# A change to a kernel

A Trainium2 kernel in raw Bass. Each change is traced through the code before it is run; then its result is given, and at the end why.

## The inputs

From the reference program:

~~~python
kernel_name = 'mk_perceiver_d2_seqx_r2_5acb4f'
~~~

The reference program's inputs, by name, type and shape:

~~~text
x: float32 [32, 32, 512]
ctx_1024: float32 [32, 257, 512]
L0_xattn_Wq: float32 [512, 512]
L0_xattn_bq: float32 [512]
L0_xattn_Wk: float32 [512, 512]
L0_xattn_bk: float32 [512]
L0_xattn_Wv: float32 [512, 512]
L0_xattn_bv: float32 [512]
L0_xattn_Wo: float32 [512, 512]
L0_xattn_bo: float32 [512]
L0_attn_Wq: float32 [512, 512]
L0_attn_Wk: float32 [512, 512]
L0_attn_Wv: float32 [512, 512]
L0_attn_gate_w: float32 [512, 512]
L0_attn_gate_b: float32 [512]
L0_attn_p_w: float32 [512, 512]
L0_attn_p_b: float32 [512]
L0_attn_out_w: float32 [512, 512]
L0_attn_out_b: float32 [512]
L0_attn_clock_w: float32 [512, 16]
L0_attn_clock_b: float32 [16]
L0_attn_ln1_g: float32 [512]
L0_attn_ln1_b: float32 [512]
L0_attn_ln2_g: float32 [512]
L0_attn_ln2_b: float32 [512]
L0_attn_mlp_w1: float32 [512, 2048]
L0_attn_mlp_b1: float32 [2048]
L0_attn_mlp_w2: float32 [2048, 512]
L0_attn_mlp_b2: float32 [512]
L0_ffn_Wg: float32 [512, 2048]
L0_ffn_bg: float32 [2048]
L0_ffn_Wu: float32 [512, 2048]
L0_ffn_bu: float32 [2048]
L0_ffn_Wd: float32 [2048, 512]
L0_ffn_bd: float32 [512]
L0_ffn_Wq: float32 [512, 512]
L0_ffn_keys: float32 [4, 64, 2, 64]
L0_ffn_down_embed: float32 [2048, 512]
L0_ffn_up_embed: float32 [2048, 512]
L1_xattn_ln_g: float32 [512]
L1_xattn_ln_b: float32 [512]
L1_xattn_Wq: float32 [512, 1024]
L1_xattn_Wkv: float32 [512, 2048]
L1_xattn_Wm: float32 [512, 1024]
L1_xattn_Wo: float32 [1024, 512]
L1_xattn_bo: float32 [512]
L1_attn_A: float32 [128]
L1_attn_Wb: float32 [512, 128]
L1_attn_bb: float32 [128]
L1_attn_Wc: float32 [128, 512]
L1_attn_bc: float32 [512]
L1_attn_Wd: float32 [512, 512]
L1_attn_bd: float32 [512]
L1_attn_Wdelta: float32 [512, 128]
L1_attn_bdelta: float32 [128]
L1_ffn_fast_b: float32 [16, 16]
L1_ffn_w_fc: float32 [2048, 512]
L1_ffn_w_proj: float32 [512, 2048]
L1_ffn_u: float32 [2048, 16]
L1_ffn_v: float32 [16, 512]
L1_ffn_gate: float32 []
~~~

## The kernel

This version passes the check below. Parts that the changes do not touch are left out, as marked.

~~~python
import numpy as np
import concourse.bass as bass
from concourse import mybir
from contextlib import ExitStack
B, L, D = 32, 32, 512
N = B * L
M = 257
KT_ = D // 128
TT = N // 128
C2 = N // 512
F = 2048
NQ = F // 512
TOPK = int(2 * np.log(L))
NKEYS, NEXP, PH = 64, 2048, 4
HD1, H1 = 64, 16
INNER = HD1 * H1
# ... lines 17 to 19 left out
PAIRS = B // 2
GROUPS = [(w, half) for w in ("dk", "dv", "dq") for half in range(2)]
# ... lines 22 to 58 left out
TABLE_AT, at = {}, 0
# ... lines 60 to 68 left out
COLUMN_AT, at = {}, 0
# ... lines 70 to 73 left out
def perceiver(nc, dram, out):
# ... lines 75 to 80 left out
    with ctx:
        def sb(name, shape, dt=f32):
            return ctx.enter_context(nc.sbuf_tensor(name, shape, dt))
        def sem(name):
            return ctx.enter_context(nc.semaphore(name))
        consts = sb("consts", [128, TABLE_COLS])
        cols = sb("cols", [128, COLUMN_COLS])
        def tab(name, rows=128):
            a, n = TABLE_AT[name]
            return consts[0:rows, a:a + n]
# ... lines 91 to 95 left out
        moments = sb("moments", [128, 96])
        scales = sb("scales", [128, 80])
        f32r = mybir.dt.float32r
        last_high, last_low = sb("last_high", [128, 4, 32], f32r), sb("last_low", [128, 4, 32], f32r)
        last_raw = tab("rot").rearrange("p (k b) -> p k b", k=4)
# ... lines 101 to 106 stand in the diff
            def shared(name, shape):
                return until_last.enter_context(nc.sbuf_tensor(name, shape, f32))
            Y = shared("Y", [128, 4, N])
            XN = shared("XN", [128, 4, N])
            H = shared("H", [128, 2, 4, N])
            arena = shared("arena", [128, 6, 4, 512])
            RN = 18048
            R = shared("R", [128, RN])
        def over(n):
            until_last.enter_context(nc.sbuf_tensor(f"skip{len(skips)}", [128, n], f32))
            skips.append(n)
        skips = []
        with ExitStack() as until_last:
            def part(name, shape):
                return until_last.enter_context(nc.sbuf_tensor(name, shape, f32r))
            y_low = part("y_low", [128, 4, N])
            y_high = part("y_high", [128, 4, N])
# ... lines 124 to 128 left out
        with ExitStack() as until_last:
            def shared_r(name, shape):
                return until_last.enter_context(nc.sbuf_tensor(name, shape, f32r))
# ... lines 132 to 152 left out
        with ExitStack() as until_last:
            def rounded_part(name, shape):
                return until_last.enter_context(nc.sbuf_tensor(name, shape, f32r))
# ... lines 156 to 163 left out
        with ExitStack() as until_last:
            def small_ints(name, shape):
                return until_last.enter_context(nc.sbuf_tensor(name, shape, mybir.dt.bfloat16))
# ... lines 167 to 171 left out
        with ExitStack() as until_last:
            over(28672 + 4608)
            count_tab = small_ints("count_tab", [128, TT, NQ * 4 * PH * 2])
            over(1024)
            rank_tab = small_ints("rank_tab", [128, TT, PH * NKEYS * 2])
# ... lines 177 to 182 left out
        def region(spec, base=R, limit=RN):
            got, at = {}, 0
            for name, shape in spec:
                n = int(np.prod(shape))
                ap = base[:, at:at + n]
                if len(shape) == 2:
                    ap = ap.rearrange("p (a b) -> p a b", a=shape[0])
                elif len(shape) == 3:
                    ap = ap.rearrange("p (a b c) -> p a b c", a=shape[0], b=shape[1])
                got[name] = ap
                at += n
            assert at <= limit, (at, limit)
            return got
        banks = [ctx.enter_context(nc.psum_tensor(f"bank{i}", [128, 512], f32)) for i in range(8)]
        act_bank_full, act_bank_free = sem("act_bank_full"), sem("act_bank_free")
        dve_bank_full, dve_bank_free = sem("dve_bank_full"), sem("dve_bank_free")
# ... lines 199 to 204 left out
        values_turned, values_full = sem("values_turned"), sem("values_full")
# ... lines 206 to 212 left out
        a_std, a_var = sem("a_std"), sem("a_var")
        cx_ready, top_ready, topexp_ready = sem("cx_ready"), sem("top_ready"), sem("topexp_ready")
        w_ready, w_stored, m_loaded, mt_ready, m_zero = (sem("w_ready"), sem("w_stored"), sem("m_loaded"),
                                                         sem("mt_ready"), sem("m_zero"))
        n_var, n_std = sem("n_var"), sem("n_std")
# ... lines 218 to 224 stand in the diff
            "e_a", "e_sp", "e_cum", "e_exp", "e_hh", "e_wd", "e_wdb", "f_abs", "f_rs", "f_round", "f_tern",
            "f_vhi", "f_vlo", "f_yhi", "f_hi", "f_q", "f_lo", "f_zhi", "n_plain")}
        class Units:
            def __init__(self, banks):
                self.banks, self.at, self.n = banks, {}, 0
# ... lines 230 to 234 left out
        UA, UV = Units(banks[0:4]), Units(banks[4:8])
        loads, slot_of, load_no, uses = [], {}, {}, [0] * 6
# ... lines 237 to 246 left out
        def rows4(w, r0=0, c0=0, nc_=512):
            return dram[w][r0:r0 + 512, c0:c0 + nc_].rearrange("(k p) n -> p k n", p=128)
        for n_, w in (("aq", "L0_xattn_Wq"), ("ak", "L0_xattn_Wk"), ("av", "L0_xattn_Wv"), ("ao", "L0_xattn_Wo"),
                      ("bv", "L0_attn_Wv"), ("bq", "L0_attn_Wq"), ("bk", "L0_attn_Wk"), ("bg", "L0_attn_gate_w"),
                      ("bp", "L0_attn_p_w"), ("bo", "L0_attn_out_w")):
# ... lines 252 to 284 left out
        for g_, (w, half) in enumerate(GROUPS):
            plan((w, half), rows4(PROJ[w][0], 0, PROJ[w][1] + 512 * half), g_ % 2)
        for half in range(2):
# ... lines 288 to 297 left out
        xtm, ctm = XN[:, :, :].rearrange("p a b -> p (a b)").rearrange("p (t d) -> p t d", t=8), \
            Y[:, :, :].rearrange("p a b -> p (a b)").rearrange("p (t d) -> p t d", t=8)
        ctxT32 = Y
        VA = H[:, 0].rearrange("p a b -> p (a b)").rearrange("p (t d) -> p t d", t=8)
        first_keys = R[:, 16896:17408]
        def first_high_of(i):
            return first_high[:, i] if i < 2 else late_high[:, i - 2]
        NS = region([("st", (TT, 6)), ("mv", (TT, 2)), ("std", (1, TT)), ("std1", (1, TT)), ("ratio", (1, TT)), ("warm", (1, 1))],
# ... lines 306 to 318 stand in the diff
        RD = region([("vtail", (2, 1024)), ("pt", (4, 512))], base=R2, limit=4096)
        RD["vt"] = Y[:, :, :].rearrange("p b (a n) -> p b a n", a=4)
        kts = [R[:, 5152 * i:5152 * i + 5152].rearrange("p (o i m) -> p o i m", o=8, i=2) for i in range(2)]
        last_rows = R[:, 9248:10272]
        RDm = region([("m256", (8, 32))], base=R[:, 14400:15592], limit=1192)
        RDa = region([("p", (4, 612)), ("k", (2, 8, 64))], base=arena[:, 2:4, :, :].rearrange("p s a b -> p (s a b)"), limit=4096)
        XNf = XN[:, :, :].rearrange("p a b -> p (a b)")
        RDx = region([("o", (8, CT)), ("q", (2, 8, 64)), ("ptail", (1, 512)), ("aot", (2, 256))], base=XNf, limit=4096)
# ... lines 327 to 385 left out
        def normed(eng, l, c):
            eng.wait_ge(act_bank_free, UA.at[("feat", l, c, 3)] + 1)
        def b1_order(j):
            return [(o, c) for c in range(C2) for o in range(4)] if j == 0 else [(o, c) for o in range(4) for c in range(C2)]
        def ch(c):
            return slice(512 * c, 512 * c + 512)
        def cs(cc):
            return slice(CT * cc, CT * cc + CT)
        def tl(t):
            return slice(128 * t, 128 * t + 128)
        block = ctx.enter_context(nc.Block())
        @block.tensor
        def _(pe):
            stage = [0]
            mm = nc.tensor.matmul
# ... lines 401 to 405 left out
            def open_act(key):
                u = UA.new(key)
                if u >= 4:
                    pe.wait_ge(act_bank_free, u - 3)
                return UA.banks[u % 4]
            def open_dve(key):
                u = UV.new(key)
                if u >= 4:
                    pe.wait_ge(dve_bank_free, u - 3)
                return UV.banks[u % 4]
            def on_act(key):
                pe.wait_ge(act_bank_free, UA.at[key] + 1)
# ... lines 418 to 425 left out
            def linear(bank, w, cols_, x, xc, more=False):
                for k in range(4):
                    last = mm(bank, w[:, k, cols_], x[:, k, xc], start=(k == 0), stop=(k == 3 and not more))
                return last
# ... lines 430 to 435 left out
            def features(l, c, key="feat"):
                if c:
                    on_dve(("lt", l, 7))
                else:
                    on_act(("lt", l, 3))
                for k in range(4):
                    b = open_act((key, l, c, k))
                    for i in range(4):
                        last = nc.tensor.transpose(b[:, tl(i)], LNS[l]["z"](4 * c + i)[:, tl(k)], tab("ident"))
                    last.then_inc(act_bank_full, 1)
# ... lines 446 to 460 left out
                pe.wait_ge(S["a_xn"] if t % 2 else xn_tile, t // 2 + 1)
# ... lines 462 to 599 left out
            def values(o):
                for u in range(4):
                    if u in (2, 3) and o < 2:
                        project_half("bp", o + 2, u - 2)
                    elif u in (2, 3) and o == 2:
                        first_sums(u - 2, 1, 2)
                    elif u and o == 3:
                        first_sums(u - 1, 0, 3)
                    on_act(("s", o, 3))
                    b = open_dve(("pv", o, u))
                    for t in range(2):
                        tt = 2 * u + t
                        for h in range(4):
                            for i in range(4):
                                r = slice(32 * i, 32 * i + 32)
                                last = mm(b[r, 33 * (4 * t + h):33 * (4 * t + h) + 33], RB["p"][r, h, 32 * tt:32 * tt + 32],
                                          RB["v"][r, tt, 4 * o + h, :], start=True, stop=True, tile_position=(32 * i, 32 * i))
                    last.then_inc(dve_bank_full, 1)
# ... lines 618 to 683 left out
            def split_linear(b, name, o, high, low, c, new=False):
                n = piece_no[(name, o)]
                pe.wait_ge(S["w_low"], n + 1)
                for k in range(4):
                    if new:
                        pe.wait_ge(S["x_low"], 4 * c + k + 1)
# ... lines 690 to 693 left out
            def down(name, j, ready, first, then=None):
                for c in range(C2):
                    pe.wait_ge(ready, first + 8 * j + (4 * c + 4 if (name, j) == ("b2", 0) else 7 + c))
                    for o in range(4):
                        b = open_dve((name, j, c, o))
                        split_linear(b, (name, j), o, hid_high, hid_low, c).then_inc(dve_bank_full, 1)
                        if c == C2 - 1:
                            piece_used[piece_no[((name, j), o)]] = (dve_bank_full, UV.n)
# ... lines 702 to 713 stand in the diff
            features(2, 0)
# ... lines 715 to 736 stand in the diff
                        b = open_act(("cg", j, o, c))
                        split_linear(b, ("cg", j), o, y_high, y_low, c).then_inc(act_bank_full, 1)
                        b = open_dve(("cu", j, o, c))
                        split_linear(b, ("cu", j), o, y_high, y_low, c).then_inc(dve_bank_full, 1)
                    piece_used[piece_no[(("cg", j), o)]] = (act_bank_full, UA.n)
                    piece_used[piece_no[(("cu", j), o)]] = (dve_bank_full, UV.n)
                down("cd", j, S["h_low"], 32)
            released["pieces"] = (dve_bank_full, UV.n)
            pe.wait_ge(S["c_y"], 4 * C2)
            STEPS, LEAD, LAG = TT * NQ, 3, 5
            def factors_in(n):
# ... lines 748 to 751 left out
                linear(b[:, :], W(("ce", j)), tl(t % 4), Y, ch(t // 4)).then_inc(act_bank_full, 1)
                if t == TT - 1:
                    free_after_act(("ce", j))
            def factor_rows(n):
                j, t = n // TT, n % TT
                pe.wait_ge(S["c_p"], n + 1)
# ... lines 758 to 761 left out
            def factors_out(n):
# ... lines 763 to 774 left out
                else:
                    linear(b[:, :], W(("cf", j)), tl(t % 4), SJ[j % 3], ch(t // 4)).then_inc(dve_bank_full, 1)
# ... lines 777 to 812 left out
                    last = nc.tensor.transpose(b[:, 32 * o:32 * o + 32], last_rows[0:32, tl(o)], tab("ident", 32)[:, 0:32])
                last.then_inc(act_bank_full, 1)
            def projections():
                for g_, (w, half) in enumerate(GROUPS):
# ... lines 817 to 828 left out
                    for c in range(C2):
                        if g_ == 0:
                            pe.wait_ge(S["d_xlo"], c + 1)
                        for o in range(4):
                            n = 4 * g_ + o
                            pe.wait_ge(S["d_plo"], n + 1)
                            b = open_act((w, half, o, c))
                            for k in range(4):
                                wh, wl = high[:, o, k, :], low[:, o, k, :]
                                for i, (w_, x_) in enumerate(((wh, dx_high), (wh, dx_low), (wl, dx_high))):
                                    last = mm(b[:, :], w_, x_[:, k, ch(c)], start=(k == 0 and i == 0), stop=(k == 3 and i == 2))
                            last.then_inc(act_bank_full, 1)
# ... lines 841 to 846 stand in the diff
                    two = [open_act(("sc", bb, 2 * half + par)) for par in range(2)]
                    for c in range(4):
                        for par in range(2):
                            rows = slice(64 * par, 64 * par + 64)
                            last = mm(two[par][32 * c:32 * c + 32, 0:289], RDx["q"][rows, bb // 2 % 2, 4 * half + c, tk],
                                      batch_keys(bb)[rows, 4 * half + c, :], start=True, stop=True, tile_position=(64 * par, 32 * c))
# ... lines 853 to 866 left out
                        last = nc.tensor.transpose(b[:, tl(g)], probs(bb, g, 128 * blk, 128), tab("ident"))
# ... lines 868 to 873 left out
            def weighted(bb):
# ... lines 875 to 877 left out
                def part(lhs, rhs, first, row, stop):
                    for g in range(4):
                        for c in range(4):
# ... lines 881 to 883 left out
                            else:
                                of = rhs[:, 128 * o + 64 * par:128 * o + 64 * par + 64].rearrange("p (a n) -> p a n", a=2)
                            last = mm(b[32 * c:32 * c + 32, 64 * g:64 * g + 64].rearrange("p (a n) -> p a n", a=2),
                                      lhs[:, 128 * g + 32 * c:128 * g + 32 * c + 32], of,
# ... lines 888 to 894 stand in the diff
                if i == 0:
                    pe.wait_ge(tail_full[bb // 2 % 2], 32 * (bb // 4 + 1))
                part(RDx["ptail"][64 * i:64 * i + 33, 0], RD["vtail"][64 * i:64 * i + 33, bb // 2 % 2], False, 64 * i, True
                     ).then_inc(dve_bank_full, 1)
# ... lines 899 to 921 left out
            for pr in range(PAIRS):
                b0, b1 = 2 * pr, 2 * pr + 1
                def fill(*units):
                    if pr + 1 < PAIRS:
                        memory(pr + 1, [o for o in units if pr or o not in EARLY])
                on_dve(("mem", pr, 3))
                on_act(("mem", pr, OT1 - 1))
# ... lines 929 to 939 stand in the diff
                    output(pr // (CB // 2) - 1)
                prob_blocks(b0)
                fill(4)
                prob_blocks(b1)
                fill(5)
                if pr == PAIRS - 1:
# ... lines 946 to 971 left out
            for c in range(C2):
# ... lines 973 to 976 left out
                linear(b[:, :], e_delta_b, slice(0, 128), Y, ch(c)).then_inc(act_bank_full, 1)
# ... lines 978 to 980 left out
            for c in range(C2):
                b = open_dve(("bb", c))
                linear(b[:, :], e_delta_b, slice(128, 256), Y, ch(c)).then_inc(dve_bank_full, 1)
# ... lines 984 to 989 left out
            def ed_then(b, o, c):
                mm(b[:, :], RE["wc"][:, 0, tl(o)], RE["hh"][:, 0, ch(c)], start=False, stop=True).then_inc(dve_bank_full, 1)
            four = [(i, c) for i in range(2) for c in range(C2)]
# ... lines 993 to 1075 left out
        def _(act):
            end_stage, step = common(act, act_step)
            fn = nc.scalar.activation
            def unit(key):
                u = UA.at[key]
                act.wait_ge(act_bank_full, u + 1)
                return UA.banks[u % 4]
            def copy_out(dst, src):
                fn(dst, src, ACT.Copy).then_inc(act_bank_free, 1)
# ... lines 1085 to 1099 left out
            def features(l, c, dst=None, key="feat"):
                spec = LNS[l]
                for k in range(4):
                    b = unit((key, l, c, k))
                    x = (spec["dst"] if dst is None else dst)[:, k, ch(c)]
                    if spec["g"] and dst is None:
                        fn(x, b[:, :], ACT.Identity, scale=col(spec["g"], k), bias=col(spec["b"], k)).then_inc(act_bank_free, 1)
                    else:
                        copy_out(x, b[:, :])
# ... lines 1109 to 1205 left out
            def queries_keys(o):
                for i, w in enumerate(("bq", "bk")):
                    for c in range(C2):
                        b = unit((w, o, c))
                        fn(H[:, 0, 2 + i, ch(c)], b[:, :], ACT.Square).then_inc(S["b_sq"], 1)
                        copy_out(H[:, 0, i, ch(c)], b[:, :])
            def norm_roots(o):
                fn(norms, unit(("n", o))[:, 0:128], ACT.Sqrt).then_inc(act_bank_free, 1)
# ... lines 1214 to 1253 left out
            def normed_high(c, k):
                act.wait_ge(act_bank_free, UA.at[("feat", 1, c, k)] + 1)
                fn(xn_high[:, k, ch(c)], XN[:, k, ch(c)], ACT.Copy).then_inc(S["x_high"], 1)
            def inputs(c):
                for k in range(4):
                    b = unit(("feat", 1, c, k))
                    fn(XN[:, k, ch(c)], b[:, :], ACT.Identity, scale=col(LNS[1]["g"], k), bias=col(LNS[1]["b"], k)
                       ).then_inc(act_bank_free, 1)
# ... lines 1262 to 1273 left out
            for j in range(NQ):
                for i, (o, c) in enumerate(b1_order(j)):
# ... lines 1276 to 1279 left out
                    fn(hid_raw[:, n % 2], b[:, :], ACT.Gelu, bias=col("L0_attn_mlp_b1", 4 * j + o)).then_inc(act_bank_free, 1)
                    act.wait_ge(act_bank_free, UA.at[("b1", j, o, c)] + 1)
                    fn(hid_high[:, o, ch(c)], hid_raw[:, n % 2], ACT.Copy).then_inc(S["h_high"], 1)
                    if n == 2:
                        inputs(1)
                        for m in range(4, PIECES):
# ... lines 1286 to 1308 stand in the diff
                    act.wait_ge(S["c_fac"], n + 1)
                if n >= 3:
                    act.wait_ge(S["c_mul"], n - 2)
                into = EE[n % 3].rearrange("p (x h y b) -> p x h y b", x=4, h=PH, b=2)
                for h in range(PH):
                    for x in range(4 if h == PH - 1 else 0, 8):
                        last = fn(into[:, x // 2, h, :, x % 2], RC["Ey"][:, t, h, :], ACT.Copy,
                                  scale=RC["Ex"][:, t, h, 8 * j + x:8 * j + x + 1])
                last.then_inc(S["c_ee"], 1)
            def exponentials_of(t):
                act.wait_ge(S["c_topin"], t + 1)
                fn(RT["rep"], RT["rep"], ACT.Exp)
                fn(RT["sd"], RT["sd"], ACT.Exp).then_inc(S["c_topexp"], 1)
            def hidden_high(u):
                j, o, c = u // 8, u // 2 % 4, u % 2
                vrow(("cu", j, o, c))
                fn(hid_high[:, o, ch(c)], RC["s"][:, u % 4, :], ACT.Copy).then_inc(S["h_high"], 1)
            for j in range(NQ):
                for o in range(4):
                    for c in range(C2):
# ... lines 1329 to 1334 left out
                        fn(RC["s"][:, u % 4, :], b[:, :], ACT.Silu, bias=col("L0_ffn_bg", 4 * j + o)
                           ).then_inc(act_bank_free, 1)
# ... lines 1337 to 1351 left out
            def hidden(j, t):
                b = unit(("ce", j, t))
                fn(SJ[j % 3][:, t % 4, ch(t // 4)], b[:, :], ACT.Silu).then_inc(act_bank_free, 1)
# ... lines 1355 to 1357 left out
            act.wait_ge(dve_bank_full, UV.at[("cd", 3, C2 - 1, 3)] + 1)
# ... lines 1359 to 1361 left out
            for n in range(4, TT * NQ):
# ... lines 1363 to 1367 left out
                elif j < NQ:
                    if j >= 3 and t == 0:
                        act.wait_ge(dve_bank_full, UV.at[("cf", j - 3, TT - 1)] + 1)
                    hidden(j, t)
            act.wait_ge(S["d_last"], 16)
            fn(last_high[:, :, :], last_raw, ACT.Copy).then_inc(S["d_lhi"], 1)
            act.wait_ge(dve_bank_full, UV.at[("cf", 1, TT - 1)] + 1)
            for h in range(2):
                act.wait_ge(slot_full[slot_of[("dm", h)]], 16 * load_no[("dm", h)])
                fn(wmh[:, h], W(("dm", h)), ACT.Copy).then_inc(S["d_whi"], 1)
# ... lines 1378 to 1380 left out
            fn(cth[:, :, :, :], ct_first, ACT.Copy).then_inc(S["d_chi"], 1)
# ... lines 1382 to 1447 left out
            for pr in range(PAIRS):
                b0, b1 = 2 * pr, 2 * pr + 1
# ... lines 1450 to 1538 left out
        def _(dve):
            end_stage, step = common(dve, dve_step)
            v = nc.vector
            def unit(key):
                u = UV.at[key]
                dve.wait_ge(dve_bank_full, u + 1)
                return UV.banks[u % 4]
            def on_act(key):
                dve.wait_ge(act_bank_free, UA.at[key] + 1)
# ... lines 1548 to 1765 left out
            def spread_norm(o):
                for c in range(C2):
                    for i, x in enumerate((q, k)):
                        b = unit(("n", o, i, c))
                        v.tensor_tensor(x[:, ch(c)], b[:, :], x[:, ch(c)], ALU.mult).then_inc(dve_bank_free, 1)
            def normalise(o):
                for u in range(4):
# ... lines 1773 to 1775 left out
                    v.tensor_tensor(RB["out"][:, 2 * u:2 * u + 2, :].rearrange("p t (h n) -> p (t h) n", n=32), b[:, :, 0:32],
                                    den.unsqueeze(2).to_broadcast([128, 8, 32]), ALU.mult).then_inc(dve_bank_free, 1)
# ... lines 1778 to 1797 left out
            for c in range(C2):
                for o in range(4):
# ... lines 1800 to 1802 left out
                    v.scalar_tensor_tensor(Y[:, o, ch(c)], b[:, :], col("L0_attn_out_b", o), Y[:, o, ch(c)], ALU.add, ALU.add
                                           ).then_inc(dve_bank_free, 1)
                    if (o, c) == (0, 1):
                        statistics(1, 0)
            def inputs_low(c):
                for k in range(4):
                    dve.wait_ge(S["x_high"], 4 * c + k + 1)
                    v.tensor_tensor(xn_low[:, k, ch(c)], XN[:, k, ch(c)], xn_high[:, k, ch(c)].bitcast(f32), ALU.subtract
                                    ).then_inc(S["x_low"], 1)
# ... lines 1812 to 1819 left out
            for j in range(NQ):
                for i, (o, c) in enumerate(b1_order(j)):
                    n = 8 * j + i
                    dve.wait_ge(S["h_high"], n + 1)
                    v.tensor_tensor(hid_low[:, o, ch(c)], hid_raw[:, n % 2], hid_high[:, o, ch(c)].bitcast(f32), ALU.subtract
# ... lines 1825 to 1827 left out
                        for m in range(4, PIECES):
                            split_low(m)
                    elif n in (4, 5):
                        rows = ch(n - 4)
# ... lines 1832 to 1844 stand in the diff
                on_act(("sim", t))
                for n in range(8):
                    sim = RC["sim"][:, t, 64 * n:64 * n + 64]
                    last = v.max(RT["tv"][:, n, :], sim)
                step(last)
            def route_places(t):
                for n in range(8):
                    sim = RC["sim"][:, t, 64 * n:64 * n + 64]
# ... lines 1853 to 1868 left out
            def route_chosen(t):
# ... lines 1870 to 1872 left out
                v.tensor_tensor(RT["sd"], RC["sim"][:, t, :].rearrange("p (n k) -> p n k", n=8),
                                RT["tv"][:, :, 0:1].to_broadcast([128, 8, 64]), ALU.subtract).then_inc(S["c_topin"], 1)
# ... lines 1875 to 1895 left out
            def route_factors(t):
# ... lines 1897 to 1899 left out
                dve.wait_ge(S["c_topexp"], t + 1)
# ... lines 1901 to 1910 left out
                v.tensor_tensor(RC["Ex"][:, t], RT["sd"][:, 0:4, 0:32], rz.to_broadcast([128, PH, 32]), ALU.mult
                                ).then_inc(S["c_fac"], 1)
# ... lines 1913 to 1917 left out
            def spread(j, t):
                n = TT * j + t
                if n < TT:
                    dve.wait_ge(S["c_fac"], n + 1)
# ... lines 1922 to 1932 left out
                v.tensor_tensor(flat, chosen[:, :], EE[n % 3], ALU.mult).then_inc(S["c_mul"], 1)
# ... lines 1934 to 1953 left out
            for j in range(NQ):
                for o in range(4):
                    for c in range(C2):
# ... lines 1957 to 1962 left out
                        v.scalar_tensor_tensor(RC["s"][:, u % 4, :], b[:, :], col("L0_ffn_bu", 4 * j + o), RC["s"][:, u % 4, :],
                                               ALU.add, ALU.mult).then_inc(dve_bank_free, 1)
# ... lines 1965 to 1987 left out
            def from_factors(n):
                j, t = n // TT, n % TT
                if n >= STEPS - 4:
                    b = unit(("cf", j, t))
                    v.tensor_tensor(XT[:, :, tl(t)], b[:, :].rearrange("p (o n) -> p o n", o=4), XT[:, :, tl(t)], ALU.add
                                    ).then_inc(dve_bank_free, 1)
                else:
                    add_to_stream(("cf", j, t), t % 4, t // 4)
            def memory_low(h):
                dve.wait_ge(S["d_whi"], h + 1)
                v.tensor_tensor(wml[:, h], W(("dm", h)), wmh[:, h].bitcast(f32), ALU.subtract).then_inc(S["d_wlo"], 1)
# ... lines 1999 to 2009 left out
            v.tensor_tensor(last_low[:, :, :], last_raw, last_high[:, :, :].bitcast(f32), ALU.subtract).then_inc(S["d_llo"], 1)
# ... lines 2011 to 2016 left out
            v.tensor_tensor(ctl[:, :, :, :], ct_first, cth[:, :, :, :].bitcast(f32), ALU.subtract).then_inc(S["d_clo"], 1)
# ... lines 2018 to 2023 left out
            def d_piece_low(n):
                if n < 4 * len(GROUPS):
                    dve.wait_ge(S["d_phi"], n + 1)
                    v.tensor_tensor(dp_low[n // 4 % 2][:, n % 4], W(GROUPS[n // 4])[:, :, tl(n % 4)],
                                    dp_high[n // 4 % 2][:, n % 4].bitcast(f32), ALU.subtract).then_inc(S["d_plo"], 1)
            def turn_values(pr):
                on_act(("mem", pr, OT1 - 1))
                stored(("mem", pr, 3))
                if pr:
                    dve.wait_ge(values_full, 256 * pr)
                for i in range(2):
# ... lines 2035 to 2040 stand in the diff
                    for par in range(2):
                        u = UA.at[("sc", bb, 2 * half + par)]
                        dve.wait_ge(act_bank_full, u + 1)
                        last = v.reduce_max(small[:, x + par:x + par + 1], UA.banks[u % 4][:, 0:289], AX.X)
                    step(last)
                    v.tensor_scalar(small[:, x:x + 2], small[:, x:x + 2], -HD1 ** -0.5, None, ALU.mult).then_inc(S["d_max"], 1)
            def memory(pr, units=(2, 3)):
                for o in units:
# ... lines 2049 to 2052 left out
                    v.tensor_copy(kts[pr % 2][:, o, :, 0:256], b[:, :].rearrange("p (i m) -> p i m", i=2)).then_inc(dve_bank_free, 1)
            def weighted(bb):
                b, i = unit(("pv", bb)), bb % 2
                v.tensor_tensor(RDx["aot"][:, i, :].rearrange("p (g d) -> p g d", g=4),
                                b[:, 0:256].rearrange("p (g d) -> p g d", g=4),
                                small[:, 24 + 4 * i:28 + 4 * i].unsqueeze(2).to_broadcast([128, 4, 64]), ALU.mult
                                ).then_inc(dve_bank_free, 1)
            def output(cc):
                for o in range(4):
                    x = XT[:, o, cs(cc)]
                    v.scalar_tensor_tensor(x, unit(("dw", cc, o))[:, 0:CT], col("L1_xattn_bo", o), x, ALU.add, ALU.add
                                           ).then_inc(dve_bank_free, 1)
# ... lines 2065 to 2074 left out
                if n == 7:
                    split_low(1)
            memory(1)
            for pr in range(PAIRS):
                b0, b1 = 2 * pr, 2 * pr + 1
# ... lines 2080 to 2087 stand in the diff
                    output(pr // (CB // 2) - 1)
                for bb in (b0, b1):
                    for blk in range(2):
                        v.tensor_copy(RD["pt"][:, 2 * (bb % 2) + blk, :], unit(("prT", bb, blk))[:, :]).then_inc(dve_bank_free, 1)
                v.tensor_copy(RDx["ptail"][:, 0, :], unit(("ptail", pr))[:, :]).then_inc(dve_bank_free, 1)
                if pr + 2 < PAIRS:
# ... lines 2094 to 2106 left out
            dve.wait_ge(S["f_abs"], 2 * PAIRS)
# ... lines 2108 to 2120 left out
            def rounded_up(n, j):
                row = unit(("rs", j))
                def factors():
                    at_ = slice(512 * j, 512 * j + 512)
                    dve.wait_ge(in_small, 112)
                    v.tensor_tensor(u_row[0:LR], u_raw[0:LR, at_], row[0:LR, :], ALU.mult).then_inc(dve_bank_free, 1)
# ... lines 2127 to 2131 left out
            v.tensor_copy(proj_row, unit(("rs", "p"))[:, :]).then_inc(dve_bank_free, 1)
# ... lines 2133 to 2146 left out
            for c in range(C2):
                b = unit(("bb", c))
                v.scalar_tensor_tensor(bbar[:, ch(c)], b[:, :], col("L1_attn_bb"), dl[:, ch(c)], ALU.add, ALU.mult
                                       ).then_inc(dve_bank_free, 1)
# ... lines 2151 to 2157 left out
            dve.wait_ge(dve_bank_free, UV.at[("bb", C2 - 1)] + 1)
# ... lines 2159 to 2164 left out
            v.tensor_tensor(v_parts[:, 1], vT, v_parts[:, 0].bitcast(f32), ALU.subtract).then_inc(S["f_vlo"], 1)
# ... lines 2166 to 2218 left out
        def _(pool):
# ... lines 2220 to 2226 left out
            pool.wait_ge(dve_bank_full, UV.at[("cu", NQ - 1, 3, C2 - 1)] + 1)
            pool.wait_ge(S["h_low"], 32 + 8 * NQ)
            for c in range(C2):
                for k in range(4):
                    g.tensor_tensor(Y[:, k, ch(c)], y_high[:, k, ch(c)].bitcast(f32), y_low[:, k, ch(c)].bitcast(f32), ALU.add
                                    ).then_inc(S["c_y"], 1)
# ... lines 2233 to 2235 left out
            pool.wait_ge(act_bank_free, UA.at["m256"] + 1)
# ... lines 2237 to 2255 left out
        def _(sp):
# ... lines 2257 to 2267 left out
            sp.dma_start(ctm, dram["ctx32"]).then_inc(in_ctx32, 16)
            sp.dma_start(consts[:, :], dram["tables"]).then_inc(in_consts, 16)
            sp.dma_start(cols[:, :], dram["columns"]).then_inc(in_consts, 16)
            sp.dma_start(xtm, dram["x_tokens"]).then_inc(in_xtm, 16)
            for i in range(2):
                sp.dma_start(RA["bias"][:, i, :], dram["first_bias"][i:i + 1, :].to_broadcast([128, D])).then_inc(in_small, 16)
            load(0)
            load(1)
            sp.wait_ge(dve_bank_full, UV.at[("ldk", TT - 1)] + 1)
            sp.wait_ge(act_bank_full, UA.at[("ldk", TT - 2)] + 1)
            sp.dma_start(ctxT32[:, :, :], dram["ctx32T"]).then_inc(S["a_ctx"], 16)
            load(2)
            load(3)
            sp.dma_start(XT[:, :, :], dram["xT"].rearrange("(k p) n -> p k n", p=128)).then_inc(in_xT, 16)
# ... lines 2282 to 2294 left out
            load(5)
            load(8)
            load(4)
            sp.dma_start(RB["cw"], dram["L0_attn_clock_w"].rearrange("(k p) n -> p k n", p=128)).then_inc(in_small, 16)
            sp.wait_ge(stage_done, 4)
# ... lines 2300 to 2311 stand in the diff
                    slot_last.update({s_: "pieces" for s_ in range(2, 6)})
                load(i)
            two = dram["ctxT"].rearrange("(k p) (b m) -> p k b m", p=128, m=M)
            def load_ct(pr, dst):
                for i in range(2):
                    sp.dma_start(dst[:, :, i, :], two[:, :, 2 * pr + i, 0:256]).then_inc(S["d_ct"], 16)
            spill, value_rows = dram["spill"], dram["value_rows"]
            def load_pair(pr):
                if pr >= 2:
                    sp.wait_ge(S["d_self"], pr - 1)
                    sp.wait_ge(dve_bank_full, UV.at[("pv", 2 * (pr - 2) + 1)] + 1)
                sp.dma_start(RDa["k"][:, pr % 2].rearrange("p (g o) t -> p g (o t)", g=2), spill[0:2, pr].rearrange("g p n -> p g n")
                             ).then_inc(k_full[pr % 2], 16)
                for i in range(2):
                    sp.dma_start(RD["vtail"][64 * i:64 * i + 33, pr % 2], value_rows[2 * pr + i]).then_inc(tail_full[pr % 2], 16)
# ... lines 2327 to 2339 left out
            for g_, name in enumerate(GROUPS):
                load(at_ + g_)
                w, half = name
                if g_ == 0:
                    sp.wait_ge(act_bank_free, UA.at[("mrow", 1)] + 1)
                    sp.dma_start(value_rows[:, 0, :], last_rows[0:32, :]).then_inc(last_stored, 16)
                sp.wait_ge(act_bank_free, UA.at[(w, half, 3, C2 - 1)] + 1)
# ... lines 2347 to 2371 left out
            def move_values(pr):
                sp.wait_ge(values_turned, 4 * (pr + 1))
                if pr:
                    sp.wait_ge(dve_bank_full, UV.at[("pv", 2 * pr - 1)] + 1)
                for a in range(4):
                    for b in range(4):
                        sp.dma_start(RD["vt"][32 * b:32 * b + 32, :, a, :], value_turn[32 * a:32 * a + 32, :, b, :]
                                     ).then_inc(values_full, 16)
            for pr in range(PAIRS):
                if pr + 2 < PAIRS:
                    sp.wait_ge(S["d_clo"], pr + 2)
# ... lines 2383 to 2389 stand in the diff
            sp.wait_ge(dve_bank_full, UV.at[("mem", PAIRS - 1, 3)] + 1)
            sp.dma_start(e_delta_b, dram["L1_delta_b"].rearrange("(k p) n -> p k n", p=128)).then_inc(S["e_wdb"], 16)
            load_block(1)
            sp.dma_start(e_d, rows4("L1_attn_Wd")).then_inc(S["e_wd"], 16)
# ... lines 2394 to 2397 left out
            sp.dma_start(u_raw[0:LR, :], dram["uT"]).then_inc(in_small, 16)
            sp.dma_start(RE["wc"][:, 0, :], dram["L1_attn_Wc"]).then_inc(in_small, 16)
            sp.dma_start(vT, dram["vT"].rearrange("(k p) n -> p k n", p=128)).then_inc(in_small, 16)
            sp.dma_start(FB, dram["fast_bT"]).then_inc(in_small, 16)
# ... lines 2402 to 2404 left out
            for c in range(C2):
                for o in range(4):
                    sp.wait_ge(dve_bank_free, UV.at[("fp", NQ - 1, c, o)] + 1)
                    sp.dma_start(rows_out[:, o, ch(c)], XT[:, o, ch(c)]).then_inc(out_stored, 16)
# ... lines 2409 to 2415 stand in the diff
    got = {k: a[k] for k in _PLAIN}
    x = a["x"].reshape(N, D)
    got["x_tokens"] = np.ascontiguousarray(x.reshape(TT, 128, D).transpose(1, 0, 2))
    got["xT"] = np.ascontiguousarray(x.T)
    heads = a["ctx_1024"][:, 0:L, :].reshape(N, D)
    got["ctx32"] = np.ascontiguousarray(heads.reshape(TT, 128, D).transpose(1, 0, 2))
    got["ctx32T"] = np.ascontiguousarray(heads.T.reshape(4, 128, N).transpose(1, 0, 2))
# ... lines 2423 to 2435 left out
    got["first_bias"] = np.zeros((2, D), np.float32)
    for i, name in enumerate(("L0_xattn_bq", "L0_xattn_bk")):
        got["first_bias"][i] = a[name]
    keys = a["L0_ffn_keys"]
    kb = np.zeros((128, 4, 128), np.float32)
    for part in range(2):
        for h in range(4):
# ... lines 2443 to 2448 stand in the diff
    got["up_rows"] = np.ascontiguousarray(paired(a["L0_ffn_up_embed"]))
    got["L1_delta_b"] = np.ascontiguousarray(np.concatenate([a["L1_attn_Wdelta"], a["L1_attn_Wb"]], axis=1))
    got["w_fcT"] = np.ascontiguousarray(a["L1_ffn_w_fc"].T)
    got["w_projT"] = np.ascontiguousarray(a["L1_ffn_w_proj"].T)
    got["w_fc"], got["w_proj"] = a["L1_ffn_w_fc"], a["L1_ffn_w_proj"]
    got["vT"] = np.ascontiguousarray(a["L1_ffn_v"].T)
    got["fast_bT"] = np.zeros((16, 80), np.float32)
# ... lines 2456 to 2460 left out
def kernel(**inputs):
# ... lines 2462 to 2466 left out
    dram = {k: nc.dram_tensor(f"in_{k}", v.shape, f32, kind="ExternalInput").ap() for k, v in arrays.items()}
    dram["scratch"] = nc.dram_tensor("scratch", (32, 2048), f32).ap()
    dram["spill"] = nc.dram_tensor("spill", (len(GROUPS), PAIRS, 128, 256), f32).ap()
    dram["value_rows"] = nc.dram_tensor("value_rows", (B, 33, INNER), f32).ap()
# ... lines 2471 to 2474 left out
~~~

## The check

Each version is built for the chip and then run in the instruction-level simulator with its race detector on. The run must end, and the outputs must be finite and agree with the reference within bounds. A version can fail by a data race, a semaphore race, a deadlock, NaN or inf, wrong values, a read of memory that it has not written, or a refusal by the build. The simulator fills memory that was never written with NaN and refuses most reads of bytes that still belong to an earlier tile.

## Change 1, to the kernel above

~~~diff
--- before.py
+++ after.py
@@ -101,6 +101,8 @@
         with ExitStack() as until_last:
             dp_high_odd, dp_low_odd = (until_last.enter_context(nc.sbuf_tensor(n_, [128, 4, 4, 128], f32r))
                                        for n_ in ("dp_high_odd", "dp_low_odd"))
+        with ExitStack() as until_last:
+            sim_high, sim_low = (until_last.enter_context(nc.sbuf_tensor(n_, [128, 4, 512], f32r)) for n_ in ("sim_high", "sim_low"))
         value_turn = sb("value_turn", [128, 4, 4, 256])
         PIECES = 8
         with ExitStack() as until_last:
@@ -218,7 +220,7 @@
         out_stored = sem("out_stored")
         S = {n: sem(n) for n in (
             "b_ckln", "b_clock", "b_gsp", "b_gcs", "b_gcp", "b_pdif", "b_pexp", "b_sq", "b_rn", "b_cos",
-            "a_khi", "a_qhi", "a_whi", "a_wlo", "a_chi", "a_clo", "a_nm", "a_xn", "a_ahi", "a_ctx", "c_topin", "c_topexp", "c_p", "c_kb", "c_fac", "c_ee", "c_mul", "c_y", "c_wq",
+            "a_khi", "a_qhi", "a_whi", "a_wlo", "a_chi", "a_clo", "a_nm", "a_xn", "a_ahi", "a_ctx", "c_topin", "c_topexp", "c_p", "c_kb", "c_fac", "c_ee", "c_mul", "c_y", "c_wq", "c_simw",
             "w_high", "w_low", "x_high", "x_low", "h_high", "h_low",
             "d_self", "d_zero", "d_max", "d_ct", "d_chi", "d_clo", "d_whi", "d_wlo", "d_last",
             "d_lhi", "d_llo", "d_xhi", "d_xlo", "d_phi", "d_plo",
@@ -306,13 +308,14 @@
                     base=moments, limit=96)
         RB = region([("v", (8, 16, 33)), ("ot", (4, N)), ("reset", (1, N)), ("ck", (1, N)), ("p", (4, 256)), ("p2", (1, N)),
                      ("out", (8, 128)), ("rg", (1, N)), ("cw", (4, 16)), ("t", (2, N)), ("pm", (1, 32)), ("lg", (1, N))])
-        RC = region([("sim", (8, 512)), ("kb", (4, 128)), ("count_tab", (8, 64)), ("Ex", (8, PH, 32)), ("rank_tab", (8, 256)),
+        RC = region([("sim", (8, 512)), ("spare", (4, 128)), ("count_tab", (8, 64)), ("Ex", (8, PH, 32)), ("rank_tab", (8, 256)),
                      ("Ey", (8, PH, 64)), ("eq", (1, 2048)), ("s", (4, 512)), ("xv", (1, 8)),
                      ("pj", (2, 512)), ("tv", (8, 8)), ("ti", (8, 8)), ("cand", (PH, 64)), ("rep", (PH, 64)),
                      ("t8", (PH, 8)), ("na", (PH, 8)), ("z", (1, 4)), ("rz", (1, 4)), ("ge", (PH, 8)), ("rs", (PH, 8)),
                      ("sd", (8, 64)), ("sel", (PH, 64)), ("chosen", (1, 1024))])
         RT = RC
         CWQ = XN[:, 2:4].rearrange("p a b -> p (a b)").rearrange("p (k n) -> p k n", k=4)
+        key_blocks = R[:, 17408:17408 + 512].rearrange("p (j n) -> p j n", j=4)
         hid_raw = R[:, 16384:16384 + 1024].rearrange("p (i n) -> p i n", i=2)
         SJ = [H[:, 0], H[:, 1], XN]
         R2 = R[:, 10304:14400]
@@ -702,12 +705,22 @@
                             if then is not None and o == 1:
                                 on_dve((name, j, 0, 3))
                                 token_rows(then, 0)
+            def key_weights(k):
+                if k == 0:
+                    pe.wait_ge(S["c_wq"], 16)
+                    pe.wait_ge(S["c_kb"], 16)
+                b = open_dve(("simw", k))
+                for i in range(4):
+                    last = mm(b[:, tl(i)], CWQ[:, i, tl(k)], key_blocks[:, i, :], start=True, stop=True)
+                last.then_inc(dve_bank_full, 1)
             for j in range(NQ):
                 for o, c in b1_order(j):
                     b = open_act(("b1", j, o, c))
                     split_linear(b, ("b1", j), o, xn_high, xn_low, c, (j, o) == (0, 0)).then_inc(act_bank_full, 1)
                     if c == C2 - 1:
                         piece_used[piece_no[(("b1", j), o)]] = (act_bank_full, UA.n)
+                        if j == 1:
+                            key_weights(o)
                     if j == 0 and o == 2 and c == 0:
                         features(1, 1)
                 down("b2", j, S["h_low"], 0, 2 if j == NQ - 1 else None)
@@ -715,22 +728,18 @@
             on_dve(("b2", NQ - 1, 1, 3))
             token_rows(2, 1)
             end_stage()
-            pe.wait_ge(S["c_wq"], 16)
             for c in range(C2):
-                normed(pe, 2, c)
-                for o in range(4):
-                    if (o, c) == (3, 0):
-                        features(2, 1)
-                    b = open_act(("cq", o, c))
-                    linear(b[:, :], CWQ, tl(o), Y, ch(c)).then_inc(act_bank_full, 1)
-            on_act(("cq", 3, C2 - 1))
-            pe.wait_ge(S["c_kb"], 16)
-            for t in range(TT):
-                b = open_act(("sim", t))
-                for j in range(4):
-                    last = mm(b[:, tl(j)], H[:, 0, j, tl(t)], RC["kb"][:, j, :], start=True, stop=True)
-                last.then_inc(act_bank_full, 1)
-            pe.wait_ge(S["x_low"], 5 * C2)
+                if c:
+                    features(2, 1)
+                four = [open_act(("sim", 4 * c + i)) for i in range(4)]
+                for k in range(4):
+                    on_act(("feat", 2, c, k))
+                    for i in range(4):
+                        t = 4 * c + i
+                        for n, (y_, w_) in enumerate(((y_high, sim_high), (y_low, sim_high), (y_high, sim_low))):
+                            last = mm(four[i][:, :], y_[:, k, tl(t)], w_[:, k, :], start=(k == 0 and n == 0), stop=(k == 3 and n == 2))
+                        if k == 3:
+                            last.then_inc(act_bank_full, 1)
             for j in range(NQ):
                 for o in range(4):
                     for c in range(C2):
@@ -841,6 +850,14 @@
                             if c == 0 and n == 1:
                                 last_memory()
                     dp_used[g_] = (act_bank_full, UA.n)
+            def value_blocks(bb):
+                for blk in range(2):
+                    for half in range(2):
+                        b = open_dve(("vt", bb, blk, half))
+                        for o in range(4):
+                            last = nc.tensor.transpose(b[:, tl(o)], kts[bb // 2 % 2][:, 4 * half + o, bb % 2, 128 * blk:128 * blk + 128],
+                                                       tab("ident"))
+                        last.then_inc(dve_bank_full, 1)
             def attention_scores(bb):
                 tk = slice(32 * (bb % 2), 32 * (bb % 2) + 32)
                 for half in range(2):
@@ -888,7 +905,7 @@
                                       start=(first and g == 0), stop=stop, tile_position=(row or 0, 32 * c),
                                       skip_group_check=True)
                     return last
-                if i == 0:
+                if i == 0 and bb // 2 < PAIRS - 1:
                     pe.wait_ge(values_full, 256 * (bb // 2 + 1))
                 part(RD["pt"][:, 2 * i], RD["vt"][:, 2 * i], True, None, False)
                 part(RD["pt"][:, 2 * i + 1], RD["vt"][:, 2 * i + 1], False, None, False)
@@ -929,11 +946,15 @@
                 pe.wait_ge(q_full[pr % 2], 16 * (pr // 2 + 1))
                 pe.wait_ge(S["d_self"], pr + 1)
                 attention_scores(b0)
+                if pr == PAIRS - 1:
+                    value_blocks(b0)
                 fill(2)
                 fill(0, 1)
                 if pr:
                     out_rows(pr - 1)
                 attention_scores(b1)
+                if pr == PAIRS - 1:
+                    value_blocks(b1)
                 fill(3)
                 if pr and pr % (CB // 2) == 0:
                     on_act(("ot", pr - 1))
@@ -1286,23 +1307,25 @@
                             split_high(m)
                     if c == C2 - 1:
                         split_high(piece_no[(("b1", j), o)] + PIECES)
+                        if j == 1:
+                            act.wait_ge(dve_bank_full, UV.at[("simw", o)] + 1)
+                            fn(sim_high[:, o, :], UV.banks[UV.at[("simw", o)] % 4][:, :], ACT.Copy).then_inc(S["c_simw"], 1)
                 for o in range(4):
                     if j == NQ - 1 and o == 2:
                         warm()
                         deviations(2, 0)
                     split_high(piece_no[(("b2", j), o)] + PIECES)
-            features(2, 0)
+            def features_high(c):
+                for k in range(4):
+                    fn(y_high[:, k, ch(c)], unit(("feat", 2, c, k))[:, :], ACT.Copy).then_inc(S["x_high"], 1)
+            features_high(0)
             end_stage()
             deviations(2, 1)
             for c in range(C2):
-                for o in range(4):
-                    if (o, c) == (3, 0):
-                        features(2, 1)
-                    copy_out(H[:, 0, o, ch(c)], unit(("cq", o, c))[:, :])
-            for c in range(C2):
-                fn(y_high[:, :, ch(c)], Y[:, :, ch(c)], ACT.Copy).then_inc(S["x_high"], 1)
-            for t in range(TT):
-                copy_out(RC["sim"][:, t, :], unit(("sim", t))[:, :])
+                if c:
+                    features_high(1)
+                for t in range(4 * c, 4 * c + 4):
+                    copy_out(RC["sim"][:, t, :], unit(("sim", t))[:, :])
             def products(n):
                 j, t = n // TT, n % TT
                 if n < TT:
@@ -1832,13 +1855,20 @@
                         step(v.tensor_tensor(XT[:, :, rows], XT[:, :, rows], Y[:, :, rows], ALU.add))
                     if c == C2 - 1:
                         split_low(piece_no[(("b1", j), o)] + PIECES)
+                        if j == 1:
+                            dve.wait_ge(S["c_simw"], o + 1)
+                            v.tensor_tensor(sim_low[:, o, :], unit(("simw", o))[:, :], sim_high[:, o, :].bitcast(f32),
+                                            ALU.subtract).then_inc(dve_bank_free, 1)
                 down("b2", "L0_attn_mlp_b2", j, 2 if j == NQ - 1 else None)
+            def features_low(c):
+                for k in range(4):
+                    dve.wait_ge(S["x_high"], 4 * C2 + 4 * c + k + 1)
+                    v.tensor_tensor(y_low[:, k, ch(c)], UA.banks[UA.at[("feat", 2, c, k)] % 4][:, :],
+                                    y_high[:, k, ch(c)].bitcast(f32), ALU.subtract).then_inc(act_bank_free, 1)
+            features_low(0)
             end_stage()
             second_half(2)
-            for c in range(C2):
-                dve.wait_ge(S["x_high"], 4 * C2 + c + 1)
-                v.tensor_tensor(y_low[:, :, ch(c)], Y[:, :, ch(c)], y_high[:, :, ch(c)].bitcast(f32), ALU.subtract
-                                ).then_inc(S["x_low"], 1)
+            features_low(1)
             v.tensor_copy(iota8, tab("iota").unsqueeze(2).to_broadcast([128, 64, 8]))
             step(v.tensor_copy(rank8[:, 0, :], tab("rank")))
             def route_maxima(t):
@@ -2035,6 +2065,12 @@
                     for blk in range(2):
                         keys = kts[pr % 2][:, :, i, 128 * blk:128 * blk + 128].rearrange("p o (b k) -> p b o k", b=4)
                         v.transpose(value_turn[:, 2 * i + blk].rearrange("p b (o k) -> p b o k", o=8), keys).then_inc(values_turned, 1)
+            def values(bb):
+                for blk in range(2):
+                    for half in range(2):
+                        b = unit(("vt", bb, blk, half))
+                        v.tensor_copy(RD["vt"][:, 2 * (bb % 2) + blk, :, 128 * half:128 * half + 128].rearrange("p a (o n) -> p o a n", o=4),
+                                      b[:, :].rearrange("p (o a n) -> p o a n", o=4, a=4)).then_inc(dve_bank_free, 1)
             def maxima(bb):
                 for half in range(2):
                     x = 16 + 4 * (bb % 2) + 2 * half
@@ -2080,8 +2116,15 @@
                 maxima(b0)
                 if pr and pr + 1 < PAIRS:
                     memory(pr + 1, (2,))
-                turn_values(pr)
+                if pr < PAIRS - 1:
+                    turn_values(pr)
+                else:
+                    dve.wait_ge(values_full, 256 * pr)
+                    dve.wait_ge(dve_bank_full, UV.at[("pv", 2 * pr - 1)] + 1)
+                    values(b0)
                 maxima(b1)
+                if pr == PAIRS - 1:
+                    values(b1)
                 if pr and pr + 1 < PAIRS:
                     memory(pr + 1, (3,))
                 if pr and pr % (CB // 2) == 0:
@@ -2300,12 +2343,13 @@
             first_split = [i for i, l_ in enumerate(loads) if l_[0] == ("cg", 0)][0]
             for i in range(9, first_split):
                 load(i)
-            sp.wait_ge(S["x_low"], 4 * C2)
-            sp.dma_start(CWQ, rows4("L0_ffn_Wq")).then_inc(S["c_wq"], 16)
+                if loads[i][0] == ("b1", 1):
+                    sp.wait_ge(S["x_low"], 4 * C2)
+                    sp.dma_start(CWQ, rows4("wqT")).then_inc(S["c_wq"], 16)
+                    sp.dma_start(key_blocks, dram["key_blocks"]).then_inc(S["c_kb"], 16)
             load(first_split)
             load(first_split + 1)
             sp.wait_ge(stage_done, 4 * 3)
-            sp.dma_start(RC["kb"], dram["key_blocks"]).then_inc(S["c_kb"], 16)
             sp.dma_start(last_raw, dram["ctx_lastT"].rearrange("(k p) b -> p k b", p=128)).then_inc(S["d_last"], 16)
             for i in range(first_split + 2, D_FIRST):
                 if loads[i][0] == ("ce", 2):
@@ -2383,7 +2427,8 @@
                     load_ct(pr + 2, ct)
                 if pr + 1 < PAIRS:
                     load_pair(pr + 1)
-                move_values(pr)
+                if pr < PAIRS - 1:
+                    move_values(pr)
                 load_sums(2 * pr)
                 load_sums(2 * pr + 1)
             sp.wait_ge(act_bank_full, UA.at[("mem", PAIRS - 1, OT1 - 1)] + 1)
@@ -2409,7 +2454,7 @@
             sp.wait_ge(out_stored, 16 * 4 * C2)
 _PLAIN = ["L0_xattn_Wq", "L0_xattn_Wk", "L0_xattn_Wv", "L0_xattn_Wo", "L0_attn_Wq", "L0_attn_Wk", "L0_attn_Wv",
           "L0_attn_gate_w", "L0_attn_p_w", "L0_attn_out_w", "L0_attn_clock_w", "L0_attn_mlp_w1", "L0_attn_mlp_w2",
-          "L0_ffn_Wg", "L0_ffn_Wu", "L0_ffn_Wd", "L0_ffn_Wq", "L1_xattn_Wq", "L1_xattn_Wkv",
+          "L0_ffn_Wg", "L0_ffn_Wu", "L0_ffn_Wd", "L1_xattn_Wq", "L1_xattn_Wkv",
           "L1_xattn_Wm", "L1_xattn_Wo", "L1_attn_Wc", "L1_attn_Wd"]
 def layouts(inputs):
     a = {k: np.ascontiguousarray(v) for k, v in inputs.items()}
@@ -2443,6 +2488,7 @@
             o = 64 * (h % 2)
             kb[o:o + 64, 2 * part + h // 2, o:o + 64] = keys[h, :, part, :].T
     got["key_blocks"] = kb
+    got["wqT"] = np.ascontiguousarray(a["L0_ffn_Wq"].T)
     def paired(rows):
         return rows.reshape(NEXP // 128, 2, NKEYS, D).transpose(0, 2, 1, 3).reshape(NEXP, D)
     got["downT"] = np.ascontiguousarray(paired(a["L0_ffn_down_embed"]).T)
~~~

### Trace

1. Hunks in order.
 - `sim_high`, `sim_low`: f32r, [128,4,512], 8 KiB per partition each, in a stack that closes before `value_turn` is allocated.
 - Semaphore `c_simw` is added.
 - `RC["kb"]` becomes `spare` at the same size; `key_blocks` is R[17408:17920].
 - PE: `key_weights(k)` on UV banks during b1 j=1. The `cq` units go; `sim` units become three-term f32r products.
 - PE: `value_blocks` for the last pair; the `values_full` wait is skipped for that pair.
 - ACT: `sim_high` copy, `features_high`. DVE: `sim_low`, `features_low`, `values`.
 - SP: CWQ and key block loads move up; no `move_values` for the last pair.
 - Host: `wqT` is added and `L0_ffn_Wq` dropped.

2. Algebra of the folded weight. CWQ holds `wqT`, so CWQ[p,i,d] = Wq[d,128i+p]. `mm(b[:, tl(i)], CWQ[:, i, tl(k)], key_blocks[:, i, :])` gives, for rows d of block k, the sum over p of Wq[d,128i+p]·kb[p,i,n]. The old code formed q blocks and then `H[:, 0, j, tl(t)]` against `kb[:, j, :]`. The composition is the same. Each of the four column blocks has start and stop on one matmul, so a start clearing its neighbours' bits does no harm: nothing accumulates.

3. Space. The new pair is 16 KiB. `value_turn` is 4·4·256·4 = 16 KiB from the same base, and the dp odd pair is also 16 KiB. There is no growth. `value_turn` and the dp pair are filled in the D part; the printed users of `sim_high` end with the sim matmuls. Any earlier user in left-out lines is not visible.

4. RC layout. `("spare", (4, 128))` keeps 512 words, so `count_tab` stays at word 4608, matching `over(28672 + 4608)`. `key_blocks` at 17408 starts where `hid_raw` (16384 to 17408) ends, and 17920 ≤ 18048. It overlaps RC `chosen` (16912 to 17936), which routing uses only after the sims, and RB `lg` (16608 to 17632). `hid_raw` already overwrites most of `lg` during b1, and the DMA waits for x_low ≥ 8, inside the MLP part. No printed use of `lg` remains there.

5. CWQ load: does XN[:,2:4] still have readers? `inputs_low` reads XN after x_high and increments x_low; its eighth increment is its last. SP waits `x_low, 4 * C2` = 8, as before. Could that wait block PE? `load(("b1",1))` precedes it, and x_low reaches 8 through b1 j=0 and `features(1, 1)`, which need only loads already issued. The cycle does not form. Each of c_wq and c_kb gets exactly one DMA of 16.

6. simw order. In j=1, PE for o=0 issues b1 (0,0), (0,1), then simw 0; o=1 to 3 repeat. The UV sequence is b2 j=0, simw 0..3, b2 j=1. DVE consumes simw o at each c=1 trip, before `down("b2", ...)`, so the order matches. ACT waits `dve_bank_full` for simw o, copies, and increments c_simw; DVE waits o+1, reads the same bank, then frees it. The two readers of one bank are ordered. Before simw 0, PE needs the bank of an older b2 j=0 unit, which DVE has already scheduled earlier. This closes.

7. x_high and x_low counts. x_high is 8 after `normed_high`. `features_high(0)` makes 9..12 and `features_high(1)` makes 13..16. DVE waits `4 * C2 + 4 * c + k + 1`: 9 first, 12 for (0,3), 16 last. x_low stays at 8; the printed wait for 10 is removed and the remaining ones ask at most 8.

8. act_bank_free is now incremented by DVE for the feat(2,...) units. Can ACT's increments mix with them? Before feat(2,0), PE waits `on_act(("lt", l, 3))`. ACT's next printed increments are the copies of sim 0..3; those banks become full only after `on_act(("feat", 2, c, k))` for k=3, so all four DVE increments precede. For c=1, ACT issues `features_high(1)` after its sim 0..3 copies in strict FIFO; its x_high increments precede DVE's frees. Sims 4..7 again need feat(2,1,3) freed. Every count has one possible set of increments.

9. Banks. The four sims at c=0 occupy all four UA banks, each opened after the matching feat bank is freed. `features(2, 1)` reopens them after ACT copies sims 0..3, whose full increments all come at k=3. The accumulation groups sit in four different banks, so interleaving them over k cannot clear each other's bits. DVE passes `features_low(0)`, `end_stage`, `second_half(2)`, `features_low(1)`; ACT has the matching sequence. No cycle appears.

10. Aliases of y. By allocation order `y_low` lies on Y and `y_high` on XN. `features_high(0)` now writes XN while the layer's transposes still read `LNS[2]["z"]`. CWQ is the upper half of XN, and ACT waited for each simw before this, so that part is safe. Do the z tiles sit in XN[:,0:2]? The LNS definition is left out, so this stays open. Y[:,·,ch(0)] was already overwritten at this point by `features(2, 0)`. Later, `g.tensor_tensor(Y[...], y_high, y_low, ADD)` restores Y in place, so the lost direct write of Y is covered.

11. LNS[2] gain: `features_high` applies no scale or bias, whereas the old function did if `spec["g"]` was set. That spec is also left out. The host hunks and weight folding show no added gain; the printed lines give no reason to find one.

12. Numbers. high·high + low·high + high·low drops only low·low, the same form as the existing split products. Operand pairs are both f32r, and each was written as f32r.

13. Last pair values. The old path gave vt[32b+k, 2i+blk, a, 32o+p'] = K[32a+p', o, 128blk+32b+k]. The new transpose puts K[p, 4half+o, i, m] at b[m,128o+p]; the copy splits p as (a,n) and stores at column 128half+32o+n. For half=1, o=0, a=3, n=5 this is a=3, column 133: global o=4, 32·4+5 = 133. Equal. Values and prT units follow one another in the same UV order on both engines.

14. vt hazards for pr=15. DVE waits `values_full, 256 * pr` = 3840 = 15·16·16, the whole of moves 0..14, and `("pv", 29)`. So old DMA writes and PE reads are finished. PE reading the new vt: the `pt` copies follow on DVE and their in-order increments cover vt; the wait inside `weighted` is left out, but `pt` itself needs it. The `values_turned` waits printed stop at 60, matching the removed turn.

15. Does the kts read of `value_blocks(b1)` outlast a later overwrite? The E loads after `("mem", PAIRS - 1, 3)` depend on regions in left-out lines; the probability transposes come after value_blocks on PE, so a wait on those would cover it. No printed line contradicts it.

16. Weighing. Counts, bank order, layout algebra and the shared increment all close. The riskiest new access is the `y_high` write over XN before the stage ends; its CWQ part is closed by ACT's `act.wait_ge(dve_bank_full, UV.at[("simw", o)] + 1)`, while the z placement is not printed. If that fell in XN, the failure would be a data race. Nothing visible shows it, so the forecast is a pass.

Verdict before the run: it passes the check (chance of passing: 71 in 100).

### Result

The version passed the check. It also gave the right result on a Trainium2 chip.

## Why change 1 passed

A near version read memory that it had not written, or went out of bounds:

~~~text
RuntimeError: Attempt to read data for sbuf tensor sim_high (id: 17) accessed memory that's potentially conflicting with
  - y_low (line 123, 
~~~

From that version to this one:

~~~diff
--- before.py
+++ after.py
@@ -102,7 +102,7 @@
             dp_high_odd, dp_low_odd = (until_last.enter_context(nc.sbuf_tensor(n_, [128, 4, 4, 128], f32r))
                                        for n_ in ("dp_high_odd", "dp_low_odd"))
-        value_turn = sb("value_turn", [128, 4, 4, 256])
         with ExitStack() as until_last:
             sim_high, sim_low = (until_last.enter_context(nc.sbuf_tensor(n_, [128, 4, 512], f32r)) for n_ in ("sim_high", "sim_low"))
+        value_turn = sb("value_turn", [128, 4, 4, 256])
         PIECES = 8
         with ExitStack() as until_last:
~~~

The weak point was where `sim_high, sim_low` sit. Each is 4·512·4 = 8 KiB per partition, in a stack closed at once, so the next allocation starts on the same bytes. Here that is `value_turn = sb("value_turn", [128, 4, 4, 256])`, exactly 16 KiB. It is permanent, so the next stack, with `Y` first and later `y_low` over it, starts above the pair. The printed accesses to `value_turn` begin in `turn_values`, after the last sim product.

In the near version `value_turn` came first. The pair then started where `Y` and `y_low` start: by the printed shapes `sim_high` lies on `y_low[:, 0:2]` and `sim_low` on `y_low[:, 2:4]`. `features_low(0)` writes `y_low` before the sim products read `sim_high`, and those products need both at once. The message names that pair: reading `sim_high` conflicts with `y_low`. Which matmul met it first is not in the message; likely the first sim product.

The deciding rule comes from the code's overlay stacks and the message: two tensors live together may not share bytes. The near version on the chip is not run; it would likely have multiplied by overwritten weights.

The trace in hindsight. Step 3 decided it, but only in part. It rightly set the pair on the base of `value_turn`, 16 KiB each, and noted that its printed users end with the sim matmuls. It treated this as a space question and never asked what would lie under the pair if the two allocations were swapped. Step 10 had `y_low` on `Y`, but the two facts were not joined. Step 16 instead ranked `y_high` over XN as riskiest.



Steps 3, 10, 11, 14 and 15 rested partly on left-out lines: earlier users, the z tiles, the gain, the wait in `weighted`, later loads over `kts`. The pass shows that none of these broke the check in the simulator; the right chip result agrees for its run.

To carry over. When a change adds overlay tensors in a stack that closes at once, work out which later allocations start on the same bytes. Then check each one's lifetime against the new tensors, since swapping two allocation lines can put live operands on each other.
